# A change to a kernel

A Trainium2 kernel in raw Bass. Each change is traced through the code before it is run; then its result is given, and at the end why.

## The inputs

From the reference program:

~~~python
kernel_name = 'mk_conv_seq_d1_conv_nhwc512_ba675f'
_drawn_inputs = setup_inputs
def setup_inputs(seed: int = 0):
    np.random.seed(seed)
    _w = jnp.asarray
    def _rec_inputs():
        import jax
        import jax.numpy as jnp
        _gk = jax.random.key(seed)
        x = 7.22e-05 + 1 * jax.random.normal(jax.random.fold_in(_gk, 1), (16, 32, 32, 512), jnp.float32)
        return x
    x = _rec_inputs()
    def _L0_conv_setup():
        import jax, jax.numpy as jnp
        import numpy as np
        GROUPS = 32
        EPS = 1e-05
        HEAD_DIM = 64
        def group_norm(x, gamma, beta):
            B, L, C = x.shape
            g = x.reshape(B, L, GROUPS, C // GROUPS)
            mean = g.mean(axis=(1, 3), keepdims=True)
            var = g.var(axis=(1, 3), keepdims=True)
            g = (g - mean) * jax.lax.rsqrt(var + EPS)
            return g.reshape(B, L, C) * gamma + beta
        key = jax.random.key(seed)
        ks = jax.random.split(key, 4)
        B, H, W, C = (16, 32, 32, 512)
        x = jax.random.normal(ks[0], (B, H, W, C), dtype=jnp.float32)
        timesteps = jax.random.randint(ks[1], (B,), 0, 1000)
        gamma = jnp.ones((C,), jnp.float32)
        beta = jnp.zeros((C,), jnp.float32)
        w_qkv = jax.random.normal(ks[2], (C, 3 * C), dtype=jnp.float32) * (1.0 / np.sqrt(C))
        b_qkv = jnp.zeros((3 * C,), jnp.float32)
        w_out = jax.random.normal(ks[3], (C, C), dtype=jnp.float32) * (1.0 / np.sqrt(C))
        b_out = jnp.zeros((C,), jnp.float32)
        return {'x': x, 'timesteps': timesteps, 'gamma': gamma, 'beta': beta, 'w_qkv': w_qkv, 'b_qkv': b_qkv, 'w_out': w_out, 'b_out': b_out}
    _L0_conv_all = _L0_conv_setup()
    _L0_conv_in = {k: v for k, v in _L0_conv_all.items() if k in ('timesteps', 'gamma', 'beta', 'w_qkv', 'b_qkv', 'w_out', 'b_out', )}
    del _L0_conv_all
    return {
        "x": x,
        "L0_conv_timesteps": _L0_conv_in["timesteps"],
        "L0_conv_gamma": _L0_conv_in["gamma"],
        "L0_conv_beta": _L0_conv_in["beta"],
        "L0_conv_w_qkv": _L0_conv_in["w_qkv"],
        "L0_conv_b_qkv": _L0_conv_in["b_qkv"],
        "L0_conv_w_out": _L0_conv_in["w_out"],
        "L0_conv_b_out": _L0_conv_in["b_out"],
    }
def setup_inputs(seed=0):
    import zlib
    import numpy as np
    out = dict(_drawn_inputs(seed))
    spreads = {'L0_conv_gamma': (1.0, 0.2),
     'L0_conv_beta': (0.0, 0.1),
     'L0_conv_b_qkv': (0.0, 0.1),
     'L0_conv_b_out': (0.0, 0.1)}
    factors = {}
    for name, (base, spread) in spreads.items():
        noise = np.random.default_rng([zlib.crc32(name.encode()), seed]).standard_normal(out[name].shape)
        drawn = base * np.exp(spread * noise) if base else spread * noise
        out[name] = jnp.asarray(drawn.astype(out[name].dtype))
    for name, factor in factors.items():
        out[name] = (out[name] * factor).astype(out[name].dtype)
    return out
~~~

## The kernel

This version passes the check below. Parts that the changes do not touch are left out, as marked.

~~~python
from contextlib import ExitStack
import concourse.bass as bass
from concourse import mybir
F32 = mybir.dt.float32
F32R = mybir.dt.float32r
ALU = mybir.AluOpType
ACT = mybir.ActivationFunctionType
AX_X = mybir.AxisListType.X
P = 128
BATCH, HH, WW, C = 16, 32, 32, 512
L = HH * WW
D = 64
NH = C // D
NPAIR = NH // 2
CT = C // P
TT = L // P
HALF = 512
NHALF = L // HALF
GROUPS = 32
GC = C // GROUPS
EPS = 1e-5
SCALE = 1.0 / 8.0
STEPS = NH * TT
LAG = 2
# ... lines 25 to 91 stand in the diff
        self.prepares = prepares
        self.jobs, self.loops = jobs, loops
    def bank(self, job):
        return self.jobs.bank[("qk", *job[1:4]) if job[0] == "qk_part" else job]
    def before(self, bank):
        return 0 if self.loops is None else self.loops * LOOP.total[bank] + FIRST.total[bank]
    def free(self, job):
        return self.before(self.bank(job)) + self.jobs.no[job]
    def done(self, job):
        return self.before(self.bank(job)) + (self.jobs.no[job] + 1)
def build(nc, x, gamma, beta, w_qkv, b_qkv, w_out, b_out, out):
    x_flat = x.rearrange("b h w c -> (b h w c)")
    out_flat = out.rearrange("b h w c -> (b h w c)")
    with ExitStack() as ctx:
# ... lines 106 to 109 left out
        def sem(name):
            return ctx.enter_context(nc.semaphore(name))
        wqkv = sb("wqkv", [P, CT, 3 * C])
        wout = sb("wout", [P, CT, C])
# ... lines 114 to 117 left out
        bv = sb("bv", [P, CT])
        gamma_c = sb("gamma_c", [P, CT])
        beta_c = sb("beta_c", [P, CT])
        bqk = sb("bqk", [P, 2, NPAIR])
        bqk_odd = sb("bqk_odd", [D, 2, NPAIR])
        xt = sb("xt", [P, 2, C])
        xn = sb("xn", [P, CT, L])
        bn = sb("bn", [P, CT, NHALF, 6])
        carrier = sb("carrier", [P, 1])
        chan = sb("chan", [P, CT, 2])
        grp = sb("grp", [P, CT, 2])
        dev = sb("dev", [P, CT])
        dev2 = sb("dev2", [P, CT])
        gvar = sb("gvar", [P, CT])
        power = sb("power", [P, CT])
        rstd = sb("rstd", [P, CT])
        mul = sb("mul", [P, CT])
        off = sb("off", [P, CT])
        moff = sb("moff", [P, CT])
        k_stack = sb("k_stack", [P, NSLOT, L], F32R)
        k_aug = sb("k_aug", [D + 1, NSLOT, L], F32R)
        q_twin = sb("q_twin", [P, NSLOT, L], F32R)
        q_aug = sb("q_aug", [D + 1, NSLOT, L], F32R)
        v_stack = sb("v_stack", [P, TT, NPAIR, 4, D], F32R)
        mx = sb("mx", [P, TT, NHALF])
        mrow = sb("mrow", [P, TT])
        neg_max = sb("neg_max", [TT, P], F32R)
        prob = sb("prob", [P, 2, L])
        prob_hi = sb("prob_hi", [P, 2, L], F32R)
        prob_lo = sb("prob_lo", [P, 2, L], F32R)
        key_sum = sb("key_sum", [P, 2, L])
        recip = sb("recip", [P, TT])
# ... lines 150 to 156 stand in the diff
        pv = ps("pv", [P, L])
        spare = ps("spare", [P, 2, HALF])
        s_build = sem("s_build")
        s_load = sem("s_load")
        s_const = sem("s_const")
        s_x_load = [sem(f"s_x_load{i}") for i in range(2)]
        s_stat = sem("s_stat")
        s_rstd = sem("s_rstd")
        s_xn = sem("s_xn")
        s_filled = [sem(f"s_filled{i}") for i in range(2)]
        s_taken = [sem(f"s_taken{i}") for i in range(2)]
        s_qk_hi = sem("s_qk_hi")
        s_v_hi = sem("s_v_hi")
        s_bias = sem("s_bias")
        s_bias_ps = sem("s_bias_ps")
        s_rowmax = sem("s_rowmax")
        s_shift = sem("s_shift")
        s_scores = sem("s_scores")
        s_exp = sem("s_exp")
        s_hi = sem("s_hi")
        s_lo = sem("s_lo")
        s_sum = sem("s_sum")
        s_pv = sem("s_pv")
        s_o_low = sem("s_o_low")
        s_o = sem("s_o")
        s_recip_row = sem("s_recip_row")
        s_recip_all = sem("s_recip_all")
        s_o_norm = sem("s_o_norm")
        s_res = [sem(f"s_res{i}") for i in range(NRES)]
        s_res_bias = sem("s_res_bias")
        s_store = [sem(f"s_store{i}") for i in range(NRES)]
        NLOAD = 16 * (2 * CT + 2 + 2 * 2 + 2)
        NCONST = 4
        NSTAT = 7
        NSUM = TT - 1
        first = Body(None, 0, FIRST, None)
        last = Body(BATCH - 1, None, LAST, BATCH - 1)
        def looped(b):
            return Body(b, b + 1, LOOP, b)
        def half(i):
            return slice(i * HALF, (i + 1) * HALF)
        def tile(i):
# ... lines 199 to 206 stand in the diff
            def early(value):
                return value if isinstance(value, int) else sp.snap(value)
            def start_of(n, tt):
                return early(n * (L * C) + tt * P * C)
            def load_x(body, tt):
                n = body.prepares
                start = start_of(n, tt)
                if tt >= 2:
                    job = ("x", tt - 2)
                    sp.wait_ge(s_taken[body.bank(job)], body.done(job))
                elif body is not first:
                    sp.wait_ge(s_v_hi, n * TT)
                sp.dma_start(xt[:, tt % 2, :], tokens(x_flat, start)).then_inc(s_x_load[tt % 2], 16)
            def shift_row(body, job):
                h = job[1]
                sp.wait_ge(s_taken[body.bank(job)], body.done(job))
                sp.dma_start(q_aug[D:D + 1, h % NSLOT, :].bitcast(F32).rearrange("a (t p) -> a t p", p=P),
                             neg_max[:, :].bitcast(F32)
                             ).then_inc(s_shift, 16)
            def recip_rows(body, job):
# ... lines 227 to 236 stand in the diff
                start = start_of(b, tt)
                if tt < NRES:
                    steps = early(b * STEPS + STEPS)
                    sums = early(b * (NH * NSUM) + NH * NSUM)
                    sp.wait_ge(s_hi, steps)
                    sp.wait_ge(s_lo, steps)
                    sp.wait_ge(s_sum, sums)
                else:
                    sp.wait_ge(s_store[tt % NRES], b * 32 + 16)
                sp.dma_start(res(tt), tokens(x_flat, start)).then_inc(s_res[tt % NRES], 16)
            def store(body, job):
                tt = job[1]
                start = start_of(body.b, tt)
                sp.wait_ge(s_taken[body.bank(job)], body.done(job))
                sp.dma_start(tokens(out_flat, start), res(tt)).then_inc(s_store[tt % NRES], 16)
            def run(body):
                if body is not last:
                    load_x(body, 0)
                    load_x(body, 1)
                for s, (ahead, behind) in enumerate(zip(body.jobs.ahead, body.jobs.behind)):
                    if s == STEPS:
                        for tt in range(NRES):
                            load_res(body, tt)
                    for job in ahead + behind:
                        if job[0] == "x" and job[1] + 2 < TT:
                            load_x(body, job[1] + 2)
                        if job[0] == "max_row":
                            shift_row(body, job)
                        if job[0] == "reciprocal_row":
                            recip_rows(body, job)
                        if job[0] == "out":
                            store(body, job)
                            if job[1] + NRES < TT:
                                load_res(body, job[1] + NRES)
            for ct in range(CT):
                sp.dma_start(wqkv[:, ct, :], w_qkv[tile(ct), :]).then_inc(s_load, 16)
                sp.dma_start(wout[:, ct, :], w_out[tile(ct), :]).then_inc(s_load, 16)
            with nc.allow_non_contiguous_dma("a few small vectors, once"):
                sp.dma_start(gamma_c[:, :], gamma.rearrange("(t p) -> p t", p=P)).then_inc(s_load, 16)
                sp.dma_start(beta_c[:, :], beta.rearrange("(t p) -> p t", p=P)).then_inc(s_load, 16)
                sp.dma_start(bv[:, :], b_qkv[2 * C:3 * C].rearrange("(t p) -> p t", p=P)).then_inc(s_load, 16)
                for j in range(2):
                    part = b_qkv[j * C:(j + 1) * C].rearrange("(t p) -> p t", p=P)
                    sp.dma_start(bqk[:, j, :], part).then_inc(s_load, 16)
                    sp.dma_start(bqk_odd[:, j, :], part[D:P, :]).then_inc(s_load, 16)
            sp.dma_start(bias_all[:, :], b_out.rearrange("(a c) -> a c", a=1).broadcast_to([P, C])
                         ).then_inc(s_load, 16)
            run(first)
            with sp.Fori(0, BATCH - 1) as b:
                run(looped(b))
            run(last)
            for i in range(NRES):
                sp.wait_ge(s_store[i], BATCH * 32)
        @block.tensor
        def _(pe):
            def project(job, bank, ct):
                pair, which, i = job[1:4]
                return pe.matmul(bank, wqkv[:, ct, which * C + pair * P:which * C + (pair + 1) * P],
# ... lines 295 to 300 stand in the diff
                    if job[4] == 0:
                        if not (body is first and body.jobs.no[whole] == 0):
                            pe.wait_ge(s_taken[body.bank(whole)], body.free(whole))
                        if job[1] == 0:
                            pe.wait_ge(s_xn, body.prepares * CT + CT)
                    project(whole, bank, job[4])
                    return
                if kind == "qk":
                    project(job, spare[:, body.bank(job), :], CT - 1).then_inc(s_filled[body.bank(job)], 1)
                    return
                bank = spare[:, body.bank(job), :]
                if not (body is first and body.jobs.no[job] == 0):
                    pe.wait_ge(s_taken[body.bank(job)], body.free(job))
                if kind == "x":
                    tt = job[1]
                    pe.wait_ge(s_x_load[tt % 2], body.prepares * (8 * TT) + 16 * (tt // 2 + 1))
                    for ct in range(CT):
                        mm = pe.transpose(bank[:, tile(ct)], xt[:, tt % 2, tile(ct)], ident[:, :])
                elif kind == "group_mean":
                    pe.wait_ge(s_stat, body.prepares * NSTAT + 2)
                    mm = pe.matmul(bank[:, 0:2 * CT], group[:, :], chan[:, :, :].rearrange("p t s -> p (t s)"),
                                   start=True, stop=True)
                elif kind == "group_var":
                    pe.wait_ge(s_stat, body.prepares * NSTAT + 4)
                    mm = pe.matmul(bank[:, 0:CT], group[:, :], dev2[:, :], start=True, stop=True)
                elif kind == "v":
                    for ct in range(CT):
                        mm = pe.matmul(bank, xn[:, ct, tile(job[1])], wqkv[:, ct, 2 * C:3 * C],
                                       start=(ct == 0), stop=(ct == CT - 1))
# ... lines 330 to 336 stand in the diff
                    mm = pe.matmul(bank, q_twin[:, h % NSLOT, tile(qt)], k_stack[:, h % NSLOT, half(i)],
# ... lines 338 to 344 stand in the diff
                    pe.wait_ge(s_sum, body.b * (NH * NSUM) + NSUM * (h + 1))
                    for qt in range(TT):
                        mm = pe.matmul(bank[:, qt:qt + 1], key_sum[:, h % 2, tile(qt)], ones[:, 0:1],
                                       start=True, stop=True)
                elif kind == "reciprocal_row":
                    pe.wait_ge(s_o, body.b * NH + (job[1] + 1))
                    made = ("denominator", job[1])
                    if body.bank(made) != body.bank(job):
                        pe.wait_ge(s_taken[body.bank(made)], body.done(made))
                    mm = pe.transpose(bank[0:TT, 0:P], recip[:, :], ident[:, :])
                elif kind == "out":
                    if job[1] == 0:
                        pe.wait_ge(s_o_norm, body.b * NH + NH)
                    for ct in range(CT):
                        mm = pe.matmul(bank, o_cat[:, ct, tile(job[1])], wout[:, ct, :],
                                       start=(ct == 0), stop=(ct == CT - 1))
                mm.then_inc(s_filled[body.bank(job)], 1)
            def step_scores(b, s):
                h, kt = s // TT, s % TT
# ... lines 364 to 370 stand in the diff
                for i in range(NHALF):
                    mm = pe.matmul(scores[:, s % 2, half(i)], k_aug[:, slot, tile(kt)], q_aug[:, slot, half(i)],
                                   start=False, stop=True)
# ... lines 374 to 380 stand in the diff
                for i in range(NHALF):
                    pe.matmul(pv[:, half(i)], v, prob_hi[:, s % 2, half(i)], start=(kt == 0), stop=False)
                pe.wait_ge(s_lo, b * STEPS + (s + 1))
                for i in range(NHALF):
                    mm = pe.matmul(pv[:, half(i)], v, prob_lo[:, s % 2, half(i)], start=False,
                                   stop=(kt == TT - 1))
                mm.then_inc(s_pv, 1)
            def run(body):
                for bank in range(2):
                    pe.wait_ge(s_taken[bank], body.before(bank))
# ... lines 391 to 396 stand in the diff
                        do(body, job)
                    if LAG <= s < STEPS:
                        step_pv(body.b, s - LAG)
                    for job in behind:
                        do(body, job)
            pe.wait_ge(s_load, NLOAD)
            pe.wait_ge(s_const, NCONST)
            pe.wait_ge(s_bias, 5)
            for ct in range(CT):
                mm = pe.matmul(pv[:, half(0)], side[:, tile(ct)], wout[:, ct, :],
                               start=(ct == 0), stop=(ct == CT - 1))
            mm.then_inc(s_bias_ps, 1)
            for job in FIRST.ahead[0]:
                do(first, job)
            with pe.Fori(0, BATCH - 1) as b:
                run(looped(b))
            run(last)
        @block.scalar
# ... lines 415 to 420 stand in the diff
                    act.wait_ge(s_filled[body.bank(job)], body.done(job))
                if kind == "x":
                    act.activation(xn[:, :, tile(job[1])], bank.rearrange("p (t c) -> p t c", t=CT), ACT.Copy
                                   ).then_inc(taken, 1)
                if kind == "qk":
                    _, pair, which, i = job
                    for e in range(2):
                        slot = (2 * pair + e) % NSLOT
                        rows = slice(D * e, D * e + D)
                        for to in ((q_twin[0:D, slot, half(i)], q_twin[D:P, slot, half(i)]),
                                   (k_stack[0:D, slot, half(i)], k_aug[0:D, slot, half(i)]))[which]:
                            hi = act.activation(to, bank[rows, :], ACT.Identity, bias=bqk[rows, which, pair:pair + 1])
                    hi.then_inc(s_qk_hi, 1)
                if kind == "v":
                    act.activation(v_stack[:, job[1], :, 0::3, :],
# ... lines 436 to 480 stand in the diff
            with act.Fori(0, BATCH - 1) as b:
                run(looped(b))
            run(last)
        @block.vector
# ... lines 485 to 506 stand in the diff
                    dve.tensor_tensor(dev[:, :], chan[:, :, 0], grp[:, :, 0], ALU.subtract).then_inc(s_stat, 1)
                    dve.wait_ge(s_stat, n * NSTAT + 3)
                    dve.tensor_tensor(dev2[:, :], dev[:, :], dev[:, :], ALU.mult).then_inc(s_stat, 1)
                if kind == "group_var":
                    dve.scalar_tensor_tensor(out=gvar[:, :], in0=bank[:, 0:CT], scalar=EPS, in1=grp[:, :, 1],
                                             op0=ALU.add, op1=ALU.add).then_inc(taken, 1)
                    dve.wait_ge(s_rstd, n + 1)
                    dve.tensor_tensor(mul[:, :], rstd[:, :], gamma_c[:, :], ALU.mult).then_inc(s_stat, 1)
                    dve.wait_ge(s_stat, n * NSTAT + 5)
# ... lines 516 to 528 stand in the diff
                        hi = (q_twin, k_stack)[which][0:D, slot, half(i)]
                        lo = (q_aug[0:D, slot, half(i)], k_stack[D:P, slot, half(i)])[which]
                        a = dve.scalar_tensor_tensor(out=lo, in0=bank[D * e:D * e + D, :],
                                                     scalar=(bqk, bqk_odd)[e][0:D, which, pair:pair + 1], in1=hi,
                                                     op0=ALU.add, op1=ALU.subtract)
                    a.then_inc(taken, 1)
                if kind == "v":
                    tt = job[1]
                    dve.wait_ge(s_v_hi, n * TT + (tt + 1))
                    dve.tensor_tensor(v_stack[:, tt, :, 1:3, :], bank.rearrange("p (a e d) -> p a e d", e=2, d=D),
# ... lines 539 to 548 stand in the diff
                    dve.reciprocal(recip[:, :], bank[:, 0:TT]).then_inc(taken, 1)
                if kind == "out":
                    tt = job[1]
                    dve.wait_ge(s_res_bias, body.b * TT + (tt + 1))
# ... lines 553 to 559 stand in the diff
                rows = slice(D * (h % 2), D * (h % 2) + D)
                dve.wait_ge(s_o_low, b * NH + (h + 1))
                dve.tensor_tensor(o_cat[rows, h // 2, :], pv[rows, :], side[rows, :], ALU.add).then_inc(s_o, 1)
            def run(body):
# ... lines 564 to 575 stand in the diff
            dve.wait_ge(s_load, NLOAD)
            dve.wait_ge(s_bias, 1)
            for ct in range(CT):
                dve.tensor_scalar(side[:, tile(ct)], side[:, half(1)][:, tile(0)], bv[:, ct:ct + 1], None, ALU.mult
                                  ).then_inc(s_bias, 1)
            dve.wait_ge(s_bias_ps, 1)
            dve.tensor_tensor(bias_all[:, :], pv[:, half(0)], bias_all[:, :], ALU.add).then_inc(s_bias, 1)
            for job in FIRST.ahead[0]:
                do(first, job)
            with dve.Fori(0, BATCH - 1) as b:
                run(looped(b))
            run(last)
        @block.gpsimd
        def _(pool):
            def do(body, s, job):
                kind, b = job[0], body.b
# ... lines 592 to 610 stand in the diff
                pool.wait_ge(s_exp, b * STEPS + (s + 1))
                if kt == 1:
                    if h >= 2:
                        pool.wait_ge(s_recip_row, b * (16 * NH) + 16 * (h - 1))
                    pool.tensor_tensor(total, prob[:, 0, :], prob[:, 1, :], ALU.add).then_inc(s_sum, 1)
                else:
                    pool.wait_ge(s_sum, b * (NH * NSUM) + NSUM * h + (kt - 1))
                    pool.tensor_tensor(total, total, prob[:, s % 2, :], ALU.add).then_inc(s_sum, 1)
            def run(body):
# ... lines 620 to 625 stand in the diff
            pool.memset(group[:, :], 1.0 / GC).then_inc(s_build, 1)
            pool.memset(power[:, :], -0.5).then_inc(s_build, 1)
            pool.wait_ge(s_build, 3)
            pool.affine_select(out=ident[:, :], in_=ident[:, :], compare_op=ALU.not_equal, fill=1.0, base=0,
                               pattern=[[-1, P]], channel_multiplier=1).then_inc(s_const, 1)
            blocks = group[:, :].rearrange("p (g c) -> p g c", c=GC)
            pool.affine_select(out=blocks, in_=blocks, compare_op=ALU.is_ge, fill=0.0, base=0,
                               pattern=[[-GC, P // GC], [0, GC]], channel_multiplier=1).then_inc(s_build, 1)
# ... lines 634 to 637 left out
            for job in FIRST.ahead[0]:
                do(first, 0, job)
            with pool.Fori(0, BATCH - 1) as b:
                run(looped(b))
            run(last)
# ... lines 643 to 658 left out
~~~

## The check

Each version is built for the chip and then run in the instruction-level simulator with its race detector on. The run must end, and the outputs must be finite and agree with the reference within bounds. A version can fail by a data race, a semaphore race, a deadlock, NaN or inf, wrong values, a read of memory that it has not written, or a refusal by the build. The simulator fills memory that was never written with NaN and refuses most reads of bytes that still belong to an earlier tile. The race detector takes semaphore waits and drains, with what follows from them, as order. Queue order serves between TensorE's matmuls and transposes, except in the row-tile case below; on another engine it does not order a compute instruction's write after an earlier compute instruction's read, whatever the distance. It also counts as data races, when nothing orders them, two engines on one PSUM bank and 32-partition quadrant, reads included; two matmuls from different row tiles of one tiling mode into one bank and quadrant; and two Pool instructions in which different Q7 cores both read or both write the same 16 partitions, the cores being counted from each operand's start partition. A wait on an engine's compute instruction covers its earlier compute instructions. Most reads of SBUF or PSUM bytes last written under another tensor's name are refused, padding included.

## Change 1, to the kernel above

~~~diff
--- before.py
+++ after.py
@@ -25,67 +25,106 @@
 NSLOT = 4
 NRES = 4
 QK_ITEMS = 2 * NHALF
+PV_COST, PART_COST = 0.9, 0.86
+COST = {"x": 0.5, "group_mean": 0.1, "group_var": 0.1, "qk": 0.86, "v": 3.5, "max": 0.2, "max_row": 0.2,
+        "denominator": 1.8, "reciprocal_row": 0.2, "out": 3.5}
+READ = {"x": 0.8, "group_mean": 0.3, "group_var": 0.3, "qk": 3.5, "v": 1.5, "max": 0.8, "max_row": 0.4,
+        "denominator": 0.4, "reciprocal_row": 0.4, "out": 0.8}
+NO_BANK = ("qk_part", "statistics", "normalize")
+def of_next(job):
+    kind, n = job[0], job[1]
+    return kind in ("qk", "qk_part") and (n == 0 or job[1:4] in EARLY) or kind in ("max", "max_row") and n < 2
+EARLY = [(1, 0, 0)]
+def whole_qk(job):
+    return [("qk_part", *job, ct) for ct in range(CT - 1)] + [("qk", *job)]
 def schedule(prepare_next):
     ahead = [[] for _ in range(STEPS + 1)]
     behind = [[] for _ in range(STEPS + 1)]
-    def project(pair, steps):
-        for i in range(QK_ITEMS):
-            job = (pair, i // NHALF, i % NHALF)
-            a, b = steps[2 * i:2 * i + 2]
-            ahead[a] += [("qk_part", *job, 0), ("qk_part", *job, 1)]
-            ahead[b] += [("qk_part", *job, 2), ("qk", *job)]
+    def project(jobs, start):
+        for i, job in enumerate(jobs):
+            entries = whole_qk(job)
+            behind[start + 2 * i] += entries[:2]
+            behind[start + 2 * i + 1] += entries[2:]
     def maxima(h, steps):
         for qt, s in enumerate(steps):
-            ahead[s].insert(0, ("max", h, qt, 0))
-            (behind if s < STEPS else ahead)[s].append(("max", h, qt, 1))
+            ahead[s].append(("max", h, qt, 0))
+            behind[s].append(("max", h, qt, 1))
+    def qk_jobs(pair):
+        return [(pair, i // NHALF, i % NHALF) for i in range(QK_ITEMS)]
     for pair in range(1, NPAIR):
-        end = 16 * pair - 10
-        project(pair, [max(0, s) for s in (end - 8, end - 7, end - 5, end - 4, end - 3, end - 2, end - 1, end)])
-    for h in range(1, NH):
-        at = 8 * (h - 1) - 1
-        maxima(h, [max(0, at), max(0, at + 1), at + 2, at + 3, at + 4, at + 5, at + 6, at + 6])
-        ahead[at + 7].append(("max_row", h))
+        jobs = [job for job in qk_jobs(pair) if job not in EARLY]
+        project(jobs, 0 if pair == 1 else 16 * pair - 18)
+    if prepare_next:
+        for tt in range(TT):
+            behind[38 + tt].append(("x", tt))
+        for i in range(CT):
+            behind[38 + TT // 2 + i].append(("statistics", i, 0))
+        for i in range(CT):
+            behind[38 + TT + i // 2].append(("statistics", i, 1))
+        behind[48].append(("group_mean",))
+        behind[49].append(("group_var",))
+        for i in range(CT):
+            behind[50 + i // 2].append(("normalize", i))
+        project(qk_jobs(0), 51)
+        maxima(0, range(59, 64))
+    for h in range(2, NH):
+        at = 8 * (h - 1) - 2
+        maxima(h, range(at, at + 8))
+        behind[at + 8].append(("max_row", h))
     for h in range(NH - 1):
-        ahead[8 * h + 10].append(("denominator", h))
-        ahead[8 * h + 11].append(("reciprocal_row", h))
+        behind[8 * h + 9].append(("denominator", h))
+        behind[8 * h + 10].append(("reciprocal_row", h))
     tail = ahead[STEPS]
     if prepare_next:
+        max0 = [("max", 0, qt, i) for qt in range(5, TT) for i in range(NHALF)]
+        max1 = [("max", 1, qt, i) for qt in range(TT) for i in range(NHALF)]
+        tail += [("v", 0), *max0[:2], ("v", 1), ("denominator", NH - 1), *max0[2:4], ("v", 2)]
+        tail += [("reciprocal_row", NH - 1), *max0[4:], *whole_qk(EARLY[0]), ("max_row", 0)]
         for tt in range(TT):
-            ahead[39 + tt].append(("x", tt))
-        ahead[47].append(("group_mean",))
-        ahead[48].append(("group_var",))
-        project(0, range(50, 58))
-        maxima(0, [58, 59, 60, 61, 62, 63, 63, 63])
-        tail += [("v", 0), ("v", 1), ("max_row", 0), ("v", 2), ("denominator", NH - 1), ("v", 3)]
-        tail += [("reciprocal_row", NH - 1)] + [("v", tt) for tt in range(4, TT)]
+            tail += [("out", tt), *max1[2 * tt:2 * tt + 2]]
+        tail += [("v", 3), ("max_row", 1)] + [("v", tt) for tt in range(4, TT)]
     else:
-        tail += [("denominator", NH - 1), ("reciprocal_row", NH - 1)]
-    tail += [("out", tt) for tt in range(TT)]
+        tail += [("denominator", NH - 1), ("reciprocal_row", NH - 1)] + [("out", tt) for tt in range(TT)]
     return ahead, behind
 def first_schedule():
-    jobs = [("x", tt) for tt in range(TT)] + [("group_mean",), ("group_var",)]
+    jobs = [("x", tt) for tt in range(TT)] + [("statistics", ct, i) for i in range(NHALF) for ct in range(CT)]
+    jobs += [("group_mean",), ("group_var",)] + [("normalize", ct) for ct in range(CT)]
     for i in range(QK_ITEMS):
-        job = (0, i // NHALF, i % NHALF)
-        jobs += [("qk_part", *job, ct) for ct in range(CT - 1)] + [("qk", *job)]
-    jobs += [("max", 0, qt, half) for qt in range(TT) for half in range(NHALF)]
-    return [jobs + [("max_row", 0)] + [("v", tt) for tt in range(TT)]], [[]]
+        jobs += whole_qk((0, i // NHALF, i % NHALF))
+    jobs += [("max", 0, qt, half) for qt in range(TT) for half in range(NHALF)] + [("max_row", 0)]
+    for job in EARLY:
+        jobs += whole_qk(job)
+    jobs += [("max", 1, qt, half) for qt in range(TT) for half in range(NHALF)] + [("max_row", 1)]
+    return [jobs + [("v", tt) for tt in range(TT)]], [[]]
 class Jobs:
-    def __init__(self, schedule, alternate):
+    def __init__(self, schedule):
         self.ahead, self.behind = schedule
         self.bank, self.no, self.total = {}, {}, [0, 0]
+        now, free, held = 0.0, [0.0, 0.0], None
         for a, b in zip(self.ahead, self.behind):
-            for job in (j for j in a + b if j[0] != "qk_part"):
-                if alternate:
-                    bank = len(self.no) % 2
-                elif job[0] in ("v", "out"):
-                    bank = job[1] % 2
-                else:
-                    bank = 0 if job[0] == "qk" else 1
-                self.bank[job], self.no[job] = bank, self.total[bank]
-                self.total[bank] += 1
-FIRST = Jobs(first_schedule(), True)
-LOOP = Jobs(schedule(True), False)
-LAST = Jobs(schedule(False), False)
+            now += PV_COST
+            for n, job in enumerate(a + b):
+                if n == len(a):
+                    now += PV_COST
+                part = job[0] == "qk_part"
+                whole = ("qk", *job[1:4]) if part else job
+                if job[0] in NO_BANK and not part:
+                    continue
+                if whole not in self.bank:
+                    bank = 0 if free[0] <= free[1] else 1
+                    if held is not None:
+                        bank = 1 - held
+                    self.bank[whole], self.no[whole] = bank, self.total[bank]
+                    self.total[bank] += 1
+                bank = self.bank[whole]
+                now = max(now, free[bank]) + (PART_COST if part else COST[job[0]])
+                if job[0] in ("qk", "qk_part"):
+                    held = bank if part else None
+                if not part:
+                    free[bank] = now + READ[job[0]]
+FIRST = Jobs(first_schedule())
+LOOP = Jobs(schedule(True))
+LAST = Jobs(schedule(False))
 class Body:
     def __init__(self, b, prepares, jobs, loops):
         self.b = b
@@ -150,7 +189,7 @@
         recip_t = sb("recip_t", [TT, P])
         side = sb("side", [P, L])
         o_cat = sb("o_cat", [P, NPAIR, L])
-        recip_dram = nc.dram_tensor("recip_dram", [TT, P], F32, kind="Internal").ap()
+        recip_dram = nc.dram_tensor("recip_dram", [2, TT, P], F32, kind="Internal").ap()
         def res(tt):
             return prob[:, (tt % NRES) // 2, (tt % 2) * HALF:(tt % 2 + 1) * HALF]
         scores = ps("scores", [P, 2, L])
@@ -199,8 +238,13 @@
             return slice(i * P, (i + 1) * P)
         def tokens(dram, start):
             return dram[bass.ds(start, P * C)].rearrange("(p c) -> p c", c=C)
-        def image_of(body, h):
-            return body.prepares if h == 0 else body.b
+        def image_of(body, job):
+            return body.prepares if of_next(job) else body.b
+        def last_of_banks(body, jobs):
+            return [[job for job in jobs if body.bank(job) == i][-1] for i in range(2)
+                    if any(body.bank(job) == i for job in jobs)]
+        def divided_at(s):
+            return s // TT - 2 if s % TT == 0 and s >= 2 * TT else None
         block = ctx.enter_context(nc.Block())
         @block.sync
         def _(sp):
@@ -227,10 +271,10 @@
                 h = job[1]
                 rows = slice(D * (h % 2), D * (h % 2) + D)
                 sp.wait_ge(s_taken[body.bank(job)], body.done(job))
-                sp.dma_start(recip_dram[:, :], recip_t[:, :]).then_inc(s_recip_row, 16)
+                sp.dma_start(recip_dram[h % 2, :, :], recip_t[:, :]).then_inc(s_recip_row, 16)
                 sp.wait_ge(s_recip_row, body.b * (16 * NH) + 16 * (h + 1))
                 sp.dma_start(side[rows, :],
-                             recip_dram.rearrange("(a t) p -> a (t p)", a=1).broadcast_to([D, L])
+                             recip_dram[h % 2, :, :].rearrange("(a t) p -> a (t p)", a=1).broadcast_to([D, L])
                              ).then_inc(s_recip_all, 16)
             def load_res(body, tt):
                 b = body.b
@@ -295,6 +339,8 @@
                                  xn[:, ct, half(i)], start=(ct == 0), stop=(ct == CT - 1), skip_group_check=True)
             def do(body, job):
                 kind = job[0]
+                if kind in ("statistics", "normalize"):
+                    return
                 if kind == "qk_part":
                     whole = ("qk", *job[1:4])
                     bank = spare[:, body.bank(whole), :]
@@ -330,7 +376,8 @@
                 elif kind == "max":
                     _, h, qt, i = job
                     if h % 2 == 0 and qt == 0 and i == 0:
-                        made = [("qk", h // 2, which, j) for which in range(2) for j in range(NHALF)]
+                        made = [("qk", h // 2, which, j) for which in range(2) for j in range(NHALF)
+                                if (h // 2, which, j) not in EARLY]
                         other = [j for j in made if body.bank(j) != body.bank(job)]
                         if other:
                             pe.wait_ge(s_taken[body.bank(other[-1])], body.done(other[-1]))
@@ -338,7 +385,7 @@
                                    start=True, stop=True)
                 elif kind == "max_row":
                     h = job[1]
-                    pe.wait_ge(s_rowmax, image_of(body, h) * NH + (h + 1))
+                    pe.wait_ge(s_rowmax, image_of(body, job) * NH + (h + 1))
                     mm = pe.transpose(bank[0:TT, 0:P], mrow[:, :], ident[:, :])
                 elif kind == "denominator":
                     h = job[1]
@@ -364,7 +411,8 @@
                 slot = h % NSLOT
                 if kt == 0:
                     pe.wait_ge(s_shift, b * (16 * NH) + 16 * (h + 1))
-                pe.wait_ge(s_exp, b * STEPS + max(s - 1, 0))
+                if s >= 2:
+                    pe.wait_ge(s_exp, b * STEPS + (s - 1))
                 for i in range(NHALF):
                     pe.matmul(scores[:, s % 2, half(i)], k_stack[:, slot, tile(kt)], q_twin[:, slot, half(i)],
                               start=True, stop=False)
@@ -374,7 +422,7 @@
                 mm.then_inc(s_scores, 1)
             def step_pv(b, s):
                 h, kt = s // TT, s % TT
-                if kt == 0:
+                if kt == 0 and h > 0:
                     pe.wait_ge(s_o, b * NH + h)
                 v = v_stack[:, kt, h // 2, 2 * (h % 2):2 * (h % 2) + 2, :].rearrange("p a d -> p (a d)")
                 pe.wait_ge(s_hi, b * STEPS + (s + 1))
@@ -391,6 +439,8 @@
                 for s, (ahead, behind) in enumerate(zip(body.jobs.ahead, body.jobs.behind)):
                     if s < STEPS:
                         step_scores(body.b, s)
+                    if s == STEPS:
+                        pe.wait_ge(s_exp, body.b * STEPS + STEPS)
                     for n, job in enumerate(ahead):
                         if s == STEPS and n < LAG:
                             step_pv(body.b, s - LAG + n)
@@ -415,6 +465,8 @@
         def _(act):
             def do(body, job):
                 kind = job[0]
+                if kind in NO_BANK:
+                    return
                 bank = spare[:, body.bank(job), :]
                 taken = s_taken[body.bank(job)]
                 if kind in ("x", "qk", "v", "max_row", "reciprocal_row"):
@@ -436,45 +488,45 @@
                                    bank.rearrange("p (a e d) -> p a e d", e=2, d=D), ACT.Copy).then_inc(s_v_hi, 1)
                 if kind == "max_row":
                     h = job[1]
-                    if body is not first:
-                        act.wait_ge(s_shift, image_of(body, h) * (16 * NH) + 16 * h)
+                    if not (body is first and h == 0):
+                        act.wait_ge(s_shift, image_of(body, job) * (16 * NH) + 16 * h)
                     act.activation(neg_max[:, :], bank[0:TT, 0:P], ACT.Copy, scale=-1.0).then_inc(taken, 1)
                 if kind == "reciprocal_row":
-                    act.wait_ge(s_recip_row, body.b * (16 * NH) + 16 * job[1])
+                    if job[1] > 0:
+                        act.wait_ge(s_recip_row, body.b * (16 * NH) + 16 * job[1])
                     act.activation(recip_t[:, :], bank[0:TT, 0:P], ACT.Copy).then_inc(taken, 1)
             def step_exp(b, s):
                 act.wait_ge(s_scores, b * STEPS + (s + 1))
-                if s < 2:
-                    for i in range(NRES):
-                        act.wait_ge(s_store[i], b * 32)
-                else:
+                if s >= 2:
                     h, kt = (s - 2) // TT, (s - 2) % TT
                     act.wait_ge(s_lo, b * STEPS + (s - 1))
                     act.wait_ge(s_sum, b * (NH * NSUM) + NSUM * h + max(kt, 1))
                 act.activation(prob[:, s % 2, :], scores[:, s % 2, :], ACT.Exp, scale=SCALE).then_inc(s_exp, 1)
             def step_hi(b, s):
                 act.wait_ge(s_exp, b * STEPS + (s + 1))
-                act.wait_ge(s_pv, b * STEPS + max(s - 1, 0))
+                if s >= 2:
+                    act.wait_ge(s_pv, b * STEPS + (s - 1))
                 act.activation(prob_hi[:, s % 2, :], prob[:, s % 2, :], ACT.Copy).then_inc(s_hi, 1)
             def take_o_low(b, h):
                 act.wait_ge(s_pv, b * STEPS + TT * (h + 1))
-                act.wait_ge(s_o_norm, b * NH + max(h - 1, 0))
+                if h >= 2:
+                    act.wait_ge(s_o_norm, b * NH + (h - 1))
                 to, frm = D * (h % 2), D * (1 - h % 2)
                 act.activation(side[to:to + D, :], pv[frm:frm + D, :], ACT.Copy).then_inc(s_o_low, 1)
             def run(body):
                 for s, (ahead, behind) in enumerate(zip(body.jobs.ahead, body.jobs.behind)):
                     if s < STEPS:
                         step_exp(body.b, s)
-                    else:
-                        take_o_low(body.b, NH - 1)
-                    for job in ahead:
-                        do(body, job)
-                    if s < STEPS:
                         if s > TT and (s - LAG + 1) % TT == 0:
                             take_o_low(body.b, (s - LAG + 1) // TT - 1)
                         step_hi(body.b, s)
-                    for job in behind:
+                    else:
+                        take_o_low(body.b, NH - 1)
+                    for job in ahead + behind:
                         do(body, job)
+                if body is not last:
+                    for i in range(NRES):
+                        act.wait_ge(s_store[i], body.b * 32 + 32)
             act.wait_ge(s_load, NLOAD)
             for job in FIRST.ahead[0]:
                 do(first, job)
@@ -485,22 +537,25 @@
         def _(dve):
             def do(body, job):
                 kind, n = job[0], body.prepares
-                bank = spare[:, body.bank(job), :]
-                taken = s_taken[body.bank(job)]
+                if kind not in NO_BANK:
+                    bank = spare[:, body.bank(job), :]
+                    taken = s_taken[body.bank(job)]
                 if kind in ("group_mean", "group_var", "max", "denominator", "out"):
                     dve.wait_ge(s_filled[body.bank(job)], body.done(job))
-                if kind == "x" and job[1] == TT - 1:
-                    for tt in (TT - 2, TT - 1):
-                        dve.wait_ge(s_taken[body.bank(("x", tt))], body.done(("x", tt)))
-                    for ct in range(CT):
-                        for i in range(NHALF):
-                            a = dve.bn_stats(bn[:, ct, i, :], xn[:, ct, half(i)])
-                    a.then_inc(s_stat, 1)
-                    dve.wait_ge(s_stat, n * NSTAT + 1)
-                    dve.memset(carrier[:, :], 0.0)
-                    for ct in range(CT):
-                        a = dve.bn_aggr(chan[:, ct, :], bn[:, ct, :, :])
-                    a.then_inc(s_stat, 1)
+                if kind == "statistics":
+                    _, ct, i = job
+                    if ct == 0:
+                        tiles = [("x", tt) for tt in range(i * TT // 2, (i + 1) * TT // 2)]
+                        for x_job in last_of_banks(body, tiles):
+                            dve.wait_ge(s_taken[body.bank(x_job)], body.done(x_job))
+                    a = dve.bn_stats(bn[:, ct, i, :], xn[:, ct, half(i)])
+                    if ct == CT - 1 and i == NHALF - 1:
+                        a.then_inc(s_stat, 1)
+                        dve.wait_ge(s_stat, n * NSTAT + 1)
+                        dve.memset(carrier[:, :], 0.0)
+                        for j in range(CT):
+                            a = dve.bn_aggr(chan[:, j, :], bn[:, j, :, :])
+                        a.then_inc(s_stat, 1)
                 if kind == "group_mean":
                     dve.tensor_copy(grp[:, :, :].rearrange("p t s -> p (t s)"), bank[:, 0:2 * CT]).then_inc(taken, 1)
                     dve.wait_ge(taken, body.done(job))
@@ -516,13 +571,15 @@
                     dve.tensor_tensor(moff[:, :], grp[:, :, 0], mul[:, :], ALU.mult).then_inc(s_stat, 1)
                     dve.wait_ge(s_stat, n * NSTAT + 6)
                     dve.tensor_tensor(off[:, :], beta_c[:, :], moff[:, :], ALU.subtract).then_inc(s_stat, 1)
-                    dve.wait_ge(s_stat, n * NSTAT + 7)
-                    for ct in range(CT):
-                        dve.tensor_scalar(xn[:, ct, :], xn[:, ct, :], mul[:, ct:ct + 1], off[:, ct:ct + 1],
-                                          ALU.mult, ALU.add).then_inc(s_xn, 1)
+                if kind == "normalize":
+                    ct = job[1]
+                    if ct == 0:
+                        dve.wait_ge(s_stat, n * NSTAT + 7)
+                    dve.tensor_scalar(xn[:, ct, :], xn[:, ct, :], mul[:, ct:ct + 1], off[:, ct:ct + 1],
+                                      ALU.mult, ALU.add).then_inc(s_xn, 1)
                 if kind == "qk":
                     _, pair, which, i = job
-                    before = image_of(body, pair) * (NPAIR * QK_ITEMS)
+                    before = image_of(body, job) * (NPAIR * QK_ITEMS)
                     dve.wait_ge(s_qk_hi, before + (QK_ITEMS * pair + which * NHALF + i + 1))
                     for e in range(2):
                         slot = (2 * pair + e) % NSLOT
@@ -539,10 +596,12 @@
                                       v_stack[:, tt, :, 0::3, :], ALU.subtract).then_inc(taken, 1)
                 if kind == "max":
                     _, h, qt, i = job
+                    if qt == 0 and i == 0 and not (body is first and h == 0):
+                        dve.wait_ge(s_rowmax, image_of(body, job) * NH + h)
                     dve.tensor_reduce(mx[:, qt, i:i + 1], bank, AX_X, ALU.max).then_inc(taken, 1)
                     if qt == TT - 1 and i == NHALF - 1:
-                        for j in range(NHALF):
-                            end = ("max", h, qt, j)
+                        for end in last_of_banks(body, [("max", h, j // NHALF, j % NHALF)
+                                                        for j in range(TT * NHALF)]):
                             dve.wait_ge(s_taken[body.bank(end)], body.done(end))
                         dve.tensor_tensor(mrow[:, :], mx[:, :, 0], mx[:, :, 1], ALU.max).then_inc(s_rowmax, 1)
                 if kind == "denominator":
@@ -553,7 +612,8 @@
                     dve.tensor_tensor(res(tt), bank, res(tt), ALU.add).then_inc(taken, 1)
             def step_lo(b, s):
                 dve.wait_ge(s_hi, b * STEPS + (s + 1))
-                dve.wait_ge(s_pv, b * STEPS + max(s - 1, 0))
+                if s >= 2:
+                    dve.wait_ge(s_pv, b * STEPS + (s - 1))
                 dve.tensor_tensor(prob_lo[:, s % 2, :], prob[:, s % 2, :], prob_hi[:, s % 2, :], ALU.subtract
                                   ).then_inc(s_lo, 1)
             def add_o(b, h):
@@ -564,12 +624,14 @@
                 for s, (ahead, behind) in enumerate(zip(body.jobs.ahead, body.jobs.behind)):
                     if s == STEPS:
                         add_o(body.b, NH - 1)
-                    for job in ahead + behind:
+                    for job in ahead:
                         do(body, job)
                     if s < STEPS:
                         if s > TT and (s - LAG + 1) % TT == 0:
                             add_o(body.b, (s - LAG + 1) // TT - 1)
                         step_lo(body.b, s)
+                    for job in behind:
+                        do(body, job)
             dve.memset(ones[:, :], 1.0).then_inc(s_const, 1)
             dve.memset(k_aug[D:D + 1, :, :].bitcast(F32), 1.0).then_inc(s_const, 1)
             dve.memset(side[:, half(1)], 1.0).then_inc(s_bias, 1)
@@ -592,19 +654,20 @@
                 if kind == "group_var":
                     pool.wait_ge(s_taken[body.bank(job)], body.done(job))
                     pool.tensor_tensor(rstd[:, :], gvar[:, :], power[:, :], ALU.pow).then_inc(s_rstd, 1)
-                if kind == "reciprocal_row":
-                    h = job[1]
-                    rows = slice(D * (h % 2), D * (h % 2) + D)
-                    pool.wait_ge(s_sum, b * (NH * NSUM) + NSUM * (s // TT) + s % TT)
-                    pool.wait_ge(s_o, b * NH + (h + 1))
-                    pool.wait_ge(s_recip_all, b * (16 * NH) + 16 * (h + 1))
-                    pool.tensor_tensor(o_cat[rows, h // 2, :], o_cat[rows, h // 2, :], side[rows, :], ALU.mult
-                                       ).then_inc(s_o_norm, 1)
-                    pool.wait_ge(s_o_norm, b * NH + (h + 1))
+                if kind == "reciprocal_row" and job[1] == NH - 1:
+                    divide(b, s, NH - 1)
                 if kind == "out":
                     tt = job[1]
                     pool.wait_ge(s_res[tt % NRES], b * 32 + 16 * (tt // NRES + 1))
                     pool.tensor_tensor(res(tt), res(tt), bias_all[:, :], ALU.add).then_inc(s_res_bias, 1)
+            def divide(b, s, h):
+                rows = slice(D * (h % 2), D * (h % 2) + D)
+                pool.wait_ge(s_sum, b * (NH * NSUM) + NSUM * (s // TT) + s % TT)
+                pool.wait_ge(s_o, b * NH + (h + 1))
+                pool.wait_ge(s_recip_all, b * (16 * NH) + 16 * (h + 1))
+                pool.tensor_tensor(o_cat[rows, h // 2, :], o_cat[rows, h // 2, :], side[rows, :], ALU.mult
+                                   ).then_inc(s_o_norm, 1)
+                pool.wait_ge(s_o_norm, b * NH + (h + 1))
             def step_sum(b, s):
                 h, kt = s // TT, s % TT
                 total = key_sum[:, h % 2, :]
@@ -620,6 +683,8 @@
                 for s, (ahead, behind) in enumerate(zip(body.jobs.ahead, body.jobs.behind)):
                     if s < STEPS and s % TT:
                         step_sum(body.b, s)
+                    if divided_at(s) is not None:
+                        divide(body.b, s, divided_at(s))
                     for job in ahead + behind:
                         do(body, s, job)
             pool.memset(ident[:, :], 0.0).then_inc(s_build, 1)
~~~

### Trace

1. The diff, hunk by hunk.
- Scheduler: most jobs move to `behind`; `EARLY` moves (1,0,0) and the maxima of heads 0 and 1 into the previous image's body. The spare banks are chosen by a cost model with `held`.
- `recip_dram` gets two slots. `image_of` takes the job. `last_of_banks` and `divided_at` are new.
- SP: `recip_rows` uses slot `h % 2`.
- PE: skips statistics/normalize, `made` omits EARLY, new `s_exp` wait before the tail, no `s_o` wait for h = 0.
- ACT: hi now precedes the `ahead` jobs; the `s_store` waits move to the end of the body; small-index waits are dropped.
- DVE: bn_stats and normalize are split; a new `s_rowmax` wait; `behind` jobs follow `step_lo`.
- Pool: the division leaves `reciprocal_row` and runs as `divide` at s = 16, 24, ..., 64 (heads 0..6); head 7 stays with its row job.

2. Projection slots. Pair 2 starts at 14, so its first `qk` completes in behind[15], after `step_scores(15)`, the last of head 1. Pair 3 starts at 30, first `qk` at 31, when head 3 ends. Next pair 0 runs at 51..58, after head 5 ended at 47. EARLY writes slots 2 and 3 in the tail, after step 63. Each evacuation waits `s_filled`, which covers earlier PE reads. Closed.

3. Can an open projection share its bank with a max between its parts? At behind[51] parts 0 and 1 open a bank, then ("max",7,5,1) follows. `bank = 1 - held` gives it the other bank until `qk` ends the group. Closed.

4. Does max 2 miss EARLY's evacuation, now left out of `made`? DVE evacuates (1,0,1), (1,1,0), (1,1,1) later than EARLY, and the wait on the last of them covers it; DVE had itself waited `s_qk_hi`. The count for EARLY is n*16+5, following the four of pair 0. Closed.

5. Statistics. x tiles occupy 38..45, the last current `xn` read is at 37. Half 0 starts at 42 (x3 at 41), half 1 at 46 (x7 at 45), with `last_of_banks` waits. `bn_aggr` waits `s_stat` n*7+1, given by the final bn_stats. Normalize waits n*7+7, and PE waits `s_xn` n*4+4 at 51. DVE reaches behind[51] after `step_lo(51)`, which of the pv steps needs only pv(49), issued by PE before behind[51]. Closed.

6. `mx` and `mrow`. The new wait `image_of*NH + h` has head 0 of the next image waiting 8(b+1), head 1 waiting one more. max_row 0 precedes the max 1 matmuls on PE, so mrow for head 1 follows its transpose. `neg_max` waits `s_shift` 16*h. Closed.

7. Dropped waits for the first steps. PE's tail waits `s_exp` 64(b+1), covering scores(0) and scores(1) of the next body. The pv write at h = 0 is covered since `reciprocal_row` 7 waits `s_o` 8(b+1). ACT ends its body on `s_store` 32(b+1), two stores of 16 per semaphore; the loads behind them waited `s_hi`, `s_lo` and `s_sum`. Closed.

8. Deadlock at s = 9? ACT `take_o_low(0)` waits for pv(7), which PE issues after ahead[9]. That holds one max, read by DVE before `add_o`. Its bank was freed by the ahead[8] max, which DVE finishes in its step 8. Closed.

9. Slot reuse in `recip_dram`. The write for head h follows `s_o` h+1, hence `take_o_low(h)`, hence `s_o_norm` h-1, hence `divide(h-2)`, which waited `s_recip_all` 16(h-1). The previous read of that slot is complete. Closed.

10. Can two broadcasts be in flight on `s_recip_all`? `divide(h)` waits for b*128 + 16(h+1), and each side DMA adds 16. The Trainium skill's DMA page says that two DMAs in flight on one semaphore can meet a wait with the later one's engine completions, and that completion is not FIFO per issuing engine. So broadcast h+1 must be issued after `divide(h)`'s wait, or after broadcast h is known complete.

11. Middle case, h = 0. Broadcast 1 follows `reciprocal_row` 1 in behind[18]. ACT evacuates it after `step_exp(18)`, where (s-2) = 16 gives h = 2, kt = 0, and the wait is `NSUM*2 + 1` = 15. That sum is Pool's step 17, after `divide(0)` at step 16. The same chain holds for h = 5: exp(58) waits 50, the sum of step 57, after `divide(5)` at 56. Ordered.

12. Last case, h = 6. Broadcast 6 is issued for behind[58]. `divide(6)` is at Pool s = 64, after sum(63), and waits b*128+112. Broadcast 7 belongs to `reciprocal_row` 7 in the tail. Its predecessors:
- PE `denominator` 7 waits `s_sum` 56, which is sum(63), just before `divide(6)`.
- PE `reciprocal_row` 7 waits `s_o` 8. `add_o(7)` waits `s_o_low` 8, and `take_o_low(7)` waits `s_o_norm` b*8+6, which is `divide(5)`.
- ACT waits `s_recip_row` 16*7, the DRAM write of head 6, not its broadcast.
- SP waits `s_taken`, then `s_recip_row` 128, the DRAM write of head 7. `load_res` waits `s_hi`, `s_lo` and `s_sum` only.

None waits for `s_recip_all` 112 or for `divide(6)`. There is no exp(66) to supply the chain of step 11.

13. Did the old placement cover this? It divided head 6 in ahead[59], before sums 60..63, so `s_sum` 56 implied it. The move to s = 64 loses that edge, in LOOP and LAST alike.

14. Result at head 6: broadcasts 6 and 7 can both be outstanding, and the wait for 112 can be met by 7's increments while `side[0:64]` is still being written. Data exposure follows from the same gap, but the defect is in the semaphore count: different increments can meet the wait. In a timed run broadcast 6 probably lands long before, so the values would be right; the missing order remains.

15. Remaining: `divide` at 64 waits 56 sums, met by Pool itself. Tail v0 and v1 do not touch the v tiles 6 and 7 used by pv(62) and pv(63), which are issued before jobs 0 and 1. No other gap found.

16. Forecast: slots, banks and early waits hold. The unordered increment of broadcast 7 against `divide(6)`'s wait on `s_recip_all` exists in every body, independent of timing. A semaphore race is expected first, with a data race on `side` as its companion.

Verdict before the run: it fails with a semaphore race (chance of passing: 12 in 100).

### Result

The version failed with a semaphore race.

~~~text
SemaphoreRace: SP (I-288) increments semaphore 127:s_recip_all from 112 to 128 and is not ordered after Pool (I-7661)'s wait for it >= 112, which can be met by SP (I-240) (incremented it to 112) and also by this update: on hardware the wait may pass after either.
~~~

## Trying a fix

Steps 12 to 14 found it: SP's broadcast of head 7 (I-240 made 112, I-288 makes 128) follows neither broadcast 6's completion nor `divide(6)`'s wait for 112. One repair is to order consecutive broadcasts; an SP wait between them does so and keeps the division at step 64.

~~~diff
--- before.py
+++ after.py
@@ -274,4 +274,6 @@
                 sp.dma_start(recip_dram[h % 2, :, :], recip_t[:, :]).then_inc(s_recip_row, 16)
                 sp.wait_ge(s_recip_row, body.b * (16 * NH) + 16 * (h + 1))
+                if h > 0:
+                    sp.wait_ge(s_recip_all, body.b * (16 * NH) + 16 * h)
                 sp.dma_start(side[rows, :],
                              recip_dram[h % 2, :, :].rearrange("(a t) p -> a (t p)", a=1).broadcast_to([D, L])
~~~

Broadcast h now starts only after all 16 * h increments of its predecessors in the body, so an increment to 128 is ordered after those that made 112. At h = 0 the earlier `divide` of head 7 and the stores give the order. The wait asks only for a DMA already issued, so it adds no cycle. The main risk is a second fault hidden in the reordered schedule; the other semaphores and buffers, recounted, show none. Chance of passing: 86 in 100.

The patched version passed the check.

The run confirms that one more SP wait closes the reported race, and the simulator reports no other fault; the patched version was not run on a chip. The patch cures the fault. It gives up the overlap of the broadcasts of heads 6 and 7, and SP's later DMAs queue behind the new wait. An SP wait for `s_o_norm` at `body.b * NH + h` before the broadcast would be another place, but a stricter one.

## Why change 1 failed

An increment that a wait for at least a count did not include is safe when it is ordered after the wait, or after the increments that the wait counted. The message names an increment that is not ordered after the wait and could also meet it; step 12 shows that it is not ordered after the counted increments either. Before the change, the early division gave the first kind of order; the added SP wait gives the second.

A chip has the same hazard. The Trainium skill's page "DMA: Bandwidth & Descriptors" reports that two DMAs in flight on one semaphore can fill each other's count, so `divide(6)` could read `side[0:64]` before it has fully landed. A wrong result on a chip was not observed, as none was run.

The trace in hindsight. The forecast of a semaphore race was right. Steps 12 and 13 decided it: the walk through head 7's predecessors, and the old division in ahead[59] that had supplied the order. Step 11 rightly explains why earlier heads are covered, through ACT's `s_sum` wait in `step_exp`. Step 10 names both orders that would do, and the patched version supplies its second.

Step 16's "a data race on `side` as its companion" was not reported: the message names only the count. Heads 6 and 7 use different rows of `side`, so an early read of `side[0:64]` would be a consequence of the count and not a separate fault.

The pass of the patched version, which keeps the two `recip_dram` slots, agrees with step 9 and with steps 2 to 8 in the simulator.

False, without effect on the verdict: step 1, where `EARLY` is said to move the maxima of heads 0 and 1 into the previous image's body. `EARLY` holds only the projection (1, 0, 0), and the old schedule already had head 0's maxima there, in `maxima(0, [58, 59, 60, 61, 62, 63, 63, 63])`; only head 1's are newly moved there, by `max1`. Step 16's "in every body" is also too wide: the first body has no `reciprocal_row` job and no division, so the fault is in LOOP and LAST, as step 13 says.

To carry over. When a consumer's wait on a shared DMA semaphore is moved later, check for every index, the last above all, that the next DMA on that semaphore is still issued after that wait or after the earlier DMA is known complete; the chain that serves middle indices may end with the loop.
